# A change to a kernel

A Trainium2 kernel in raw Bass. Each change is traced through the code before it is run; then its result is given, and at the end why.

## The inputs

From the reference program:

~~~python
kernel_name = 'mk_vit_tower_cls_d1_tok_img768_r4_34ed23'
~~~

The reference program's inputs, by name, type and shape:

~~~text
x: float32 [16, 128, 128, 3]
cls_tok: float32 [1, 1, 192]
L0_tok_W: float32 [768, 192]
L0_tok_b: float32 [192]
L0_attn_Wq: float32 [12, 192, 16]
L0_attn_Wk: float32 [12, 192, 16]
L0_attn_Wv: float32 [12, 192, 16]
L0_attn_bq: float32 [12, 16]
L0_attn_bk: float32 [12, 16]
L0_attn_bv: float32 [12, 16]
L0_attn_Wo: float32 [192, 192]
L0_attn_bo: float32 [192]
L0_ffn_slot_params: float32 [192, 8, 4]
L0_ffn_scale: float32 []
L0_ffn_W_down: float32 [8, 192, 24]
L0_ffn_b_down: float32 [8, 24]
L0_ffn_W_up: float32 [8, 24, 192]
L0_ffn_b_up: float32 [8, 192]
~~~

## The kernel

This version passes the check below. Parts that the changes do not touch are left out, as marked.

~~~python
from contextlib import ExitStack
import concourse.bass as bass
from concourse import mybir
F32 = mybir.dt.float32
BF16 = mybir.dt.bfloat16
ALU = mybir.AluOpType
ACT = mybir.ActivationFunctionType
AX = mybir.AxisListType
B, NPATCH, D, PIX = 16, 64, 192, 768
HEADS, HD = 12, 16
TOK = NPATCH + 1
EXPERTS, SLOTS, HID = 8, 4, 24
NS = EXPERTS * SLOTS
PAIRS = B // 2
KC = 2
DC = D // KC
PC = PIX // 128
HC = HEADS // KC
HP = HEADS // 2
VW = 2 * HD + 2
QW = 32
NG = EXPERTS // 4
GROUPS = B // 4
EARLY_IMAGES = B - 4
ACT_HEADS = 3
SM_SCALE = HD ** -0.5
LN_EPS = 1e-5
L2_EPS = 1e-6
MASKED = -1e30
FIELDS_A = [("cls", D), ("btok", D), ("bo", D), ("bv", D), ("bq", KC), ("bk", KC), ("scale", 1)]
FIELDS_B = [("wq", KC * D), ("wk", KC * D), ("wv", KC * D)]
FIELDS_C = [("wo", KC * D), ("slots", KC * NS), ("wdown", KC * EXPERTS * QW), ("wup", NG * D), ("bdown", NG), ("bup", D)]
# ... lines 33 to 40 left out
def vit_tower_kernel(nc, xt, wtok, pack_a, pack_b, pack_c, out_tok, out_cls):
    with ExitStack() as ctx:
        def sb(name, shape, dt=F32):
            return ctx.enter_context(nc.sbuf_tensor(name, shape, dt))
        def sem(name):
            return ctx.enter_context(nc.semaphore(name))
        ident = sb("ident", [128, 128])
# ... lines 48 to 53 left out
        powers = sb("powers", [128, 3])
        halves = sb("halves", [DC, KC, SLOTS])
        wt = sb("wt", [128, PC, D])
# ... lines 57 to 78 left out
        xt_first = sb("xt_first", [128, PC, 128])
        xt_next = sb("xt_next", [128, PC, 128])
# ... lines 81 to 90 left out
        s_max = sb("s_max", [128, HEADS])
        s_sub = sb("s_sub", [128, HEADS, TOK])
        probs = sb("probs", [128, HEADS, NPATCH])
        probs_cls = sb("probs_cls", [128, HEADS])
        probs_t = sb("probs_t", [128, HP, 128])
        probs_cls_t = sb("probs_cls_t", [HEADS, 128])
# ... lines 97 to 99 left out
        ln2_bn = sb("ln2_bn", [128, 6])
        ln2_mv = sb("ln2_mv", [128, 2])
        ln2_s = sb("ln2_s", [128, 7])
        xn = sb("xn", [128, D])
        xn_t = sb("xn_t", [DC, KC, 129])
# ... lines 105 to 116 left out
        h_all = sb("h_all", [128, PAIRS, D])
# ... lines 118 to 129 left out
        cls_h = sb("cls_h", [64, D])
        c2_bn = sb("c2_bn", [64, 6])
        c2_mv = sb("c2_mv", [64, 2])
        c2_s = sb("c2_s", [64, 7])
        cls_xn = sb("cls_xn", [64, D])
        cls_xn_t = sb("cls_xn_t", [DC, KC, 64])
# ... lines 136 to 139 left out
        cc = sb("cc", [64, 4, NS])
        cls_comb_t = sb("cls_comb_t", [128, GROUPS, B])
        cls_out = sb("cls_out", [B, D])
        warm = sb("warm", [128, 1])
        bank = [ctx.enter_context(nc.psum_tensor(f"bank{i}", [128, 512], F32)) for i in (4, 5, 6, 7)]
        s_ps = ctx.enter_context(nc.psum_tensor("s_ps", [128, KC, 512], F32))
        pt_ps = ctx.enter_context(nc.psum_tensor("pt_ps", [128, 2, 512], F32))
        qx_ps, kl_ps, vm_ps, o_ps = bank
        cls_ps = pt_ps[:, 0, :]
        cls_end_ps = s_ps[:, 1, :]
        hid_ps = s_ps[:, 0, :]
        ys_bank = [s_ps[:, 1, :], pt_ps[:, 0, :], pt_ps[:, 1, :], s_ps[:, 0, :]]
        y_bank = [o_ps, pt_ps[:, 0, :], pt_ps[:, 1, :]]
        yc_ps = s_ps[:, 1, :]
        in_first, in_next, in_wt, in_a, in_b, in_c = (sem(n) for n in (
            "in_first", "in_next", "in_wt", "in_a", "in_b", "in_c"))
        const_a, hidden_zero, slot_step, cls_step = (sem(n) for n in ("const_a", "hidden_zero", "slot_step", "cls_step"))
        cls_values, cls_bo, cls_xn_col, slot_inv_ready = (sem(n) for n in (
            "cls_values", "cls_bo", "cls_xn_col", "slot_inv_ready"))
        (tok_done, ln1t_done, qk_done, v_done, s_done, pta_done, ptb_done, pv_done, ot_done, wo_done, xnt_done,
         ll_done, dc_done, xx_done) = (sem(n) for n in (
             "tok_done", "ln1t_done", "qk_done", "v_done", "s_done", "pta_done", "ptb_done", "pv_done", "ot_done",
# ... lines 162 to 173 left out
        hid_done, hid_ready, ys_done, ys_ready, y_done, y_ready, yc_done, yc_ready, out_sp, out_act = (sem(n) for n in (
            "hid_done", "hid_ready", "ys_done", "ys_ready", "y_done", "y_ready", "yc_done", "yc_ready",
            "out_sp", "out_act"))
        SLOT_STEPS = 10
        IDENT, POWERS, HEAD_MASK, CAUSAL, CLS_HEADS, SLOT_MASK, CONSTANTS = 2, 5, 8, 12, 15, 18, 23
        LN1_STEPS, LN2_STEPS = 5, 7
# ... lines 180 to 182 left out
        CLS = {name: i + 1 for i, name in enumerate(names)}
        def has(eng, s, n):
            if not isinstance(n, int) or n > 0:
                eng.wait_ge(s, n)
        def settled(eng):
            eng.sem_inc(passed, 1)
        def capped(n):
            return min(n, PAIRS) if isinstance(n, int) else n
        def all_slots(eng, run):
            def peeled(first, end):
                for t in range(first, end):
                    run(t, lambda k: 0 <= t + k < PAIRS)
            peeled(-2, 2)
            with eng.Fori(2, PAIRS - 2) as t:
                run(t, lambda k: True)
            peeled(PAIRS - 2, PAIRS - 1)
        block = ctx.enter_context(nc.Block())
        @block.sync
        def _(sp):
            sp.dma_start(wt[:, :, :], wtok).then_inc(in_wt, 16)
            sp.dma_start(xt_first[:, :, :], xt[0]).then_inc(in_first, 16)
            sp.dma_start(pb[:, :], pack_b).then_inc(in_b, 16)
            sp.dma_start(xt_next[:, :, :], xt[1]).then_inc(in_next, 16)
            sp.dma_start(pc[:, :], pack_c).then_inc(in_c, 16)
            with sp.Fori(2, PAIRS) as p:
                sp.wait_ge(tok_done, p)
                sp.dma_start(xt_next[:, :, :], xt[p]).then_inc(in_next, 16)
            for first, end in ((0, 3), (3, PAIRS - 2), (PAIRS - 1, PAIRS)):
                sp.wait_ge(y_ready, end)
                sp.dma_start(out_tok[:, first:end, :], h_all[:, first:end, :]).then_inc(out_sp, 16)
            sp.wait_ge(yc_ready, 1)
            sp.dma_start(out_cls, cls_out[:, :]).then_inc(out_sp, 16)
            sp.wait_ge(out_sp, 16 * 4)
        @block.gpsimd
        def _(pool):
# ... lines 218 to 248 left out
            def power(dst, src, exponents, step, n):
                pool.wait_ge(step, n)
                pool.tensor_tensor(dst, src, exponents, ALU.pow).then_inc(step, 1)
            def slot(t, there):
                early = isinstance(t, int)
                if early and t == -2:
                    power(c_rstd[:, 1:2], c_rstd[:, 0:1], powers[0:64, 0:1], cls_step, CLS["var_eps"])
                if early and t == -1:
                    power(slot_ss[:, :, :], slot_ss[:, :, :], halves[:, :, :], slot_step, 6)
                if there(-1):
                    power(ln2_s[:, 2:4], ln2_s[:, 0:2], powers[:, 1:3], ln2_step, LN2_STEPS * (t - 1) + 3)
                if there(2):
                    p = t + 2
                    power(ln1_rstd[:, 1:2], ln1_rstd[:, 0:1], powers[:, 0:1], ln1_step, LN1_STEPS * p + 3)
                    if early and p == 0:
                        pool.wait_ge(in_a, 16)
                    pool.wait_ge(h_ready, p + 1)
                    pool.tensor_tensor(h_all[:, p, :], h_tok[:, :], b_o, ALU.add).then_inc(hbo_ready, 1)
                if early and t == -1:
                    power(c2_s[:, 2:4], c2_s[:, 0:2], powers[0:64, 1:3], cls_step, CLS["norm2_3"])
                if there(-1):
                    p = t - 1
                    pool.wait_ge(disp_ready, p + 1)
                    has(pool, xx_done, p)
                    settled(pool)
                    pool.tensor_scalar(disp_cls[:, :], ident[0:64, 0:64], disp[:, 128:129], None,
                                       ALU.mult).then_inc(dcls_ready, 1)
# ... lines 276 to 279 left out
        def _(pe):
            mm, tr = pe.matmul, pe.transpose
            def two_transposes(dst, src, rows):
                for kc in range(KC):
                    last = tr(dst[0:DC, kc * rows:(kc + 1) * rows], src[0:rows, kc * DC:(kc + 1) * DC],
                              ident[0:rows, 0:rows])
                return last
            def two_chunks(dst, lhs, rhs, first=True):
                for kc in range(KC):
                    last = mm(dst, lhs(kc), rhs(kc), start=first and kc == 0, stop=kc == KC - 1)
                return last
            def cls_part(result):
                if result == "ln_turned":
                    pe.wait_ge(cls_step, CLS["ln"])
                    two_transposes(cls_ps, cls_ln, 64).then_inc(cls_step, 1)
                if result == "v_ps":
                    pe.wait_ge(in_b, 16)
                    pe.wait_ge(cls_step, CLS["ln_t"])
                    two_chunks(cls_ps[0:64, 0:D], lambda k: cls_ln_t[:, k, :], lambda k: w_v[:, k, :])\
                        .then_inc(cls_step, 1)
                if result == "v_turned":
                    pe.wait_ge(cls_step, CLS["v_heads"])
                    two_transposes(cls_ps, cls_v, 64).then_inc(cls_step, 1)
                if result == "wo_ps":
                    pe.wait_ge(in_c, 16)
                    pe.wait_ge(cls_step, CLS["v_t"])
                    two_chunks(cls_ps[0:64, 0:D], lambda k: cls_v_t[:, k, :], lambda k: w_o[:, k, :])\
                        .then_inc(cls_step, 1)
                if result == "xn_turned":
                    pe.wait_ge(cls_step, CLS["xn"])
                    two_transposes(cls_ps, cls_xn, 64).then_inc(cls_step, 1)
                if result == "logits":
                    two_chunks(cls_end_ps[0:64, 0:NS], lambda k: cls_xn_t[:, k, :], lambda k: slot_dirs[:, k, 0, :])\
                        .then_inc(cls_step, 1)
                if result == "comb_turned":
                    pe.wait_ge(cls_step, CLS["comb"])
                    tr(cls_end_ps[:, 0:64], cc[:, :, :].rearrange("p b s -> p (b s)"), ident[0:64, 0:64])\
                        .then_inc(cls_step, 1)
            def queries_and_keys(p):
                pe.wait_ge(ln1t_ready, p + 1)
                has(pe, combt_ready, p - 2)
                has(pe, dispt_ready, p - 2)
                has(pe, ctxt_ready, p - 1)
                for m in range(KC):
                    q_rhs = lambda k: ln1_t[:, k, :, 1:TOK]
                    k_rhs = lambda k: ln1_t[:, k, :, :]
                    two_chunks(qx_ps[0:DC, m * 128:(m + 1) * 128], lambda k: w_q[:, k, m * DC:(m + 1) * DC], q_rhs)
                    last = two_chunks(kl_ps[0:DC, m * 2 * TOK:(m + 1) * 2 * TOK],
                                      lambda k: w_k[:, k, m * DC:(m + 1) * DC], k_rhs)
                last.then_inc(qk_done, 1)
            def embedding(p, first=False):
                if first:
                    pe.wait_ge(in_wt, 16)
                    pe.wait_ge(in_first, 16)
                else:
                    pe.wait_ge(in_next, 16 * p)
                has(pe, slots_ready, p - 3)
                has(pe, v_ready, p - 1)
                x = xt_first if first else xt_next
                for c in range(PC):
                    last = mm(vm_ps[:, 0:D], x[:, c, :], wt[:, c, :], start=c == 0, stop=c == PC - 1)
                last.then_inc(tok_done, 1)
            def values(p):
                has(pe, h_ready, capped(p + 2))
                two_chunks(vm_ps[0:64, 0:D], lambda k: ln1_t[:, k, 0, 1:TOK], lambda k: w_v[:, k, :])
                two_chunks(vm_ps[64:128, 0:D], lambda k: ln1_t[:, k, 1, 1:TOK], lambda k: w_v[:, k, :])\
                    .then_inc(v_done, 1)
            def scores(p, m, early):
                if m == 0:
                    if early and p == 0:
                        pe.wait_ge(const_a, CAUSAL)
                    has(pe, ssub_ready, p)
                    pe.wait_ge(q_ready, p + 1)
                    pe.wait_ge(km_act_ready, p + 1)
                    pe.wait_ge(km_dve_ready, p + 1)
                dst = s_ps[:, m, 0:HC * TOK]
                mm(dst, ident_b[:, :], causal[:, :, :].rearrange("p h j -> p (h j)"), start=True, stop=False,
                   skip_group_check=True)
                for b in range(2):
                    last = mm(s_ps[64 * b:64 * b + 64, m, 0:HC * TOK], q_t[:, m, 64 * b:64 * b + 64],
                              k_heads[:, m, b, :, :].rearrange("d h j -> d (h j)"), start=False, stop=True,
                              skip_group_check=True)
                if m == KC - 1:
                    last.then_inc(s_done, 1)
            def turn_probs(p):
                pe.wait_ge(probs_ready, p + 1)
                has(pe, pta_ready, p)
                for i in range(4):
                    last = tr(pt_ps[:, 0, i * 128:(i + 1) * 128],
                              probs[:, 2 * i:2 * i + 2, :].rearrange("p h j -> p (h j)"), ident[:, :])
                last.then_inc(pta_done, 1)
                has(pe, ptb_ready, p)
                for i in range(4, HP):
                    tr(pt_ps[:, 1, (i - 4) * 128:(i - 3) * 128],
                       probs[:, 2 * i:2 * i + 2, :].rearrange("p h j -> p (h j)"), ident[:, :])
                tr(pt_ps[0:HEADS, 1, 256:384], probs_cls[:, :], ident[:, :]).then_inc(ptb_done, 1)
            def context(p, early):
                has(pe, h1_ready, p)
                pe.wait_ge(pta_ready, p + 1)
# ... lines 379 to 403 left out
            def turn_norm2(p):
                pe.wait_ge(ln2_step, LN2_STEPS * (p + 1))
                has(pe, q_ready, capped(p + 3))
                two_transposes(qx_ps, xn, 128).then_inc(xnt_done, 1)
            def logits(p, early):
                pe.wait_ge(xnt_ready, p + 1)
                has(pe, k_ready, capped(p + 3))
                if early and p == 0:
                    pe.wait_ge(cls_xn_col, 1)
                    pe.wait_ge(const_a, SLOT_MASK)
                    pe.wait_ge(slot_step, SLOT_STEPS)
                two_chunks(kl_ps[:, 0:NS], lambda k: xn_t[:, k, 0:128], lambda k: slot_dirs[:, k, 0, :])
                mm(kl_ps[0:64, 64:64 + 129], ident_b[0:64, 0:64], slot_mask[:, :], start=True, stop=False)
                two_chunks(kl_ps[0:64, 64:64 + 129],
                           lambda k: slot_dirs[:, k, :, :].rearrange("p b s -> p (b s)"),
                           lambda k: xn_t[:, k, :], first=False).then_inc(ll_done, 1)
            def turn_weights(p):
                pe.wait_ge(disp_ready, p + 1)
                pe.wait_ge(comb_ready, p + 1)
                settled(pe)
                tr(qx_ps[:, 128:256], comb[:, :, :, :].rearrange("p c b s -> p (c b s)"), ident[:, :])
                tr(qx_ps[:, 0:64], disp[:, 0:128], ident[0:64, 0:64]).then_inc(dc_done, 1)
            def slot_inputs(p):
                pe.wait_ge(dispt_ready, p + 1)
                pe.wait_ge(dcls_ready, p + 1)
                has(pe, v_ready, capped(p + 3))
                for kc in range(KC):
                    mm(vm_ps[0:DC, kc * 64:(kc + 1) * 64], xn[:, kc * DC:(kc + 1) * DC], disp_t[:, :],
                       start=True, stop=False)
                    last = mm(vm_ps[0:DC, kc * 64:(kc + 1) * 64], cls_xn[:, kc * DC:(kc + 1) * DC],
                              disp_cls[:, :], start=False, stop=True)
                last.then_inc(xx_done, 1)
            def slot(t, there):
                early = isinstance(t, int)
                if there(1):
                    queries_and_keys(t + 1)
                if early and t == -1:
                    cls_part("v_turned")
                if there(2):
                    embedding(t + 2, early and t == -2)
                if early and t == -2:
                    pe.wait_ge(const_a, IDENT)
                    cls_part("ln_turned")
                    cls_part("v_ps")
                if early and t == -1:
                    cls_part("wo_ps")
                if early and t == 0:
                    cls_part("xn_turned")
                if there(-1):
                    turn_norm2(t - 1)
                if there(0):
                    if early and t == 0:
                        pe.wait_ge(cls_xn_col, 1)
                    turn_probs(t)
                if there(-1):
                    logits(t - 1, early)
                if there(0):
                    context(t, early)
                if there(1):
                    values(t + 1)
                    scores(t + 1, 0, early)
                if there(-1):
                    turn_weights(t - 1)
                if there(0):
                    turn_context(t)
# ... lines 469 to 476 left out
            def hidden_units(images):
                for n in range(EXPERTS):
                    g, j = divmod(n, 4)
                    at = g * 64 + images.start * SLOTS
                    last = two_chunks(hid_ps[32 * j:32 * j + 32, at:at + len(images) * SLOTS],
                                      lambda k: w_down[:, k, n, :],
                                      lambda k: slots_t[:, k, images.start:images.stop, n * SLOTS:(n + 1) * SLOTS])
                last.then_inc(hid_done, 1)
# ... lines 485 to 499 left out
            def cls_outputs(c):
                pe.wait_ge(ys_ready, c + 1)
                last = mm(yc_ps[0:B, 0:D], cls_comb_t[:, c, :], y_slots[:, c, :], start=c == 0, stop=c == GROUPS - 1)
                if c == GROUPS - 1:
                    last.then_inc(yc_done, 1)
            all_slots(pe, slot)
            pe.wait_ge(ssub_ready, PAIRS)
            pe.wait_ge(slots_ready, EARLY_IMAGES // 2)
            hidden_units(range(0, EARLY_IMAGES))
            cls_part("logits")
# ... lines 510 to 519 left out
            pe.wait_ge(cls_step, CLS["comb_t"])
            for c in range(GROUPS - 1):
                slot_outputs(c)
            turn_norm2(PAIRS - 1)
            for p in range(2):
                token_outputs(p)
            logits(PAIRS - 1, True)
# ... lines 527 to 538 left out
            cls_outputs(GROUPS - 1)
        @block.vector
        def _(dve):
            dve.memset(v_pairs[:, :, :, :], 0.0).then_inc(slot_step, 1)
            dve.memset(comb[:, :, :, :], 0.0).then_inc(slot_step, 1)
            dve.memset(hidden[:, :, :, :, :], 0.0).then_inc(hidden_zero, 1)
            dve.wait_ge(slot_step, 2)
            dve.memset(v_pairs[0:64, :, :, 2 * HD:2 * HD + 1], 1.0).then_inc(slot_step, 1)
# ... lines 547 to 557 left out
            def cls_value():
                dve.wait_ge(cls_step, CLS["v_ps"])
                dve.tensor_tensor(cls_v[:, :], cls_ps[0:64, 0:D], b_v[0:64], ALU.add).then_inc(cls_step, 1)
                dve.wait_ge(cls_step, CLS["v"])
                dve.tensor_copy(cls_v_heads[:, :, 0:2 * HD], cls_v[0:HEADS].rearrange("h (p w) -> h p w", p=HP))\
                   .then_inc(cls_step, 1)
                dve.wait_ge(cls_step, CLS["v_heads"])
                dve.wait_ge(const_a, CLS_HEADS)
                dve.tensor_tensor(cls_v_heads[:, :, 0:2 * HD], cls_v_heads[:, :, 0:2 * HD],
                                  cls_head_mask[:, :, 0:2 * HD], ALU.mult)
                dve.tensor_copy(cls_v_heads[:, :, 2 * HD:VW], cls_head_mask[:, :, 2 * HD:VW])\
                   .then_inc(cls_values, 1)
            def norm2(bn, mv, s, src, dst, step, base):
                settled(dve)
                dve.bn_stats(bn[:, :], src).then_inc(step, 1)
                dve.wait_ge(step, base + 1)
                settled(dve)
                dve.bn_aggr(mv[:, :], bn[:, :]).then_inc(step, 1)
                dve.wait_ge(step, base + 2)
                dve.tensor_scalar(s[:, 0:1], mv[:, 1:2], LN_EPS, None, ALU.add)
                dve.tensor_scalar(s[:, 1:2], mv[:, 1:2], float(D), None, ALU.mult).then_inc(step, 1)
                dve.wait_ge(step, base + 4)
                dve.tensor_scalar(s[:, 4:5], s[:, 2:3], L2_EPS, s[:, 3:4], ALU.mult, ALU.add).then_inc(step, 1)
                dve.wait_ge(step, base + 5)
                dve.reciprocal(s[:, 5:6], s[:, 4:5]).then_inc(step, 1)
                dve.wait_ge(step, base + 6)
                dve.tensor_scalar(dst, src, mv[:, 0:1], s[:, 5:6], ALU.subtract, ALU.mult).then_inc(step, 1)
            def cls_output():
                dve.wait_ge(cls_step, CLS["wo_ps"])
                dve.tensor_tensor(cls_h[:, :], cls_ps[0:64, 0:D], b_o[0:64], ALU.add).then_inc(cls_bo, 1)
                dve.wait_ge(cls_bo, 1)
                dve.tensor_tensor(cls_h[:, :], cls_h[:, :], cls_in[0:64], ALU.add).then_inc(cls_step, 1)
                dve.wait_ge(cls_step, CLS["h"])
                norm2(c2_bn, c2_mv, c2_s, cls_h[:, :], cls_xn[:, :], cls_step, CLS["h"])
            def cls_largest_logit():
                dve.wait_ge(cls_step, CLS["logits"])
                dve.tensor_reduce(cc_max[:, :], cls_end_ps[0:64, 0:NS], AX.X, ALU.max, negate=True)\
                   .then_inc(cls_step, 1)
# ... lines 596 to 626 left out
                            slot_inv[:, k, :].unsqueeze(1).to_broadcast([DC, EXPERTS, SLOTS]), ALU.mult)
                last.then_inc(slot_step, 1)
            def largest_scores(p):
                dve.wait_ge(s_done, p + 1)
                src = s_ps[:, :, 0:HC * TOK].rearrange("p m (h j) -> p m h j", j=TOK)
                dve.tensor_reduce(s_max[:, :].rearrange("p (m h) -> p m h", m=KC), src, AX.X, ALU.max)\
                   .then_inc(smax_ready, 1)
                dve.wait_ge(smax_ready, p + 1)
                has(dve, probs_ready, p)
                for m in range(KC):
                    last = dve.tensor_tensor(
                        s_sub[:, m * HC:(m + 1) * HC, :], src[:, m],
                        s_max[:, m * HC:(m + 1) * HC].unsqueeze(2).to_broadcast([128, HC, TOK]), ALU.subtract)
                last.then_inc(ssub_ready, 1)
            def residual_and_norm2(p):
                dve.wait_ge(wo_done, p + 1)
                dve.wait_ge(hbo_ready, p + 1)
                dve.tensor_tensor(h_all[:, p, :], o_ps[:, 0:D], h_all[:, p, :], ALU.add).then_inc(h1_ready, 1)
                dve.wait_ge(h1_ready, p + 1)
                has(dve, xx_done, p)
                norm2(ln2_bn, ln2_mv, ln2_s, h_all[:, p, :], xn[:, :], ln2_step, LN2_STEPS * p)
            def spread_keys(p, early):
                dve.wait_ge(k_ready, p + 1)
                has(dve, s_done, p)
                if early and p == 0:
                    dve.wait_ge(const_a, HEAD_MASK)
                for h in range(ACT_HEADS, HC):
                    last = dve.tensor_scalar(k_heads[:, :, :, h, :],
                                             k_t[:, :, :].rearrange("d m (b j) -> d m b j", j=TOK),
                                             head_mask[:, h:h + 1], None, ALU.mult)
                last.then_inc(km_dve_ready, 1)
            def norm1_statistics(p):
                dve.wait_ge(tok_done, p + 1)
                has(dve, hbo_ready, p)
                has(dve, ln1_step, LN1_STEPS * p)
                dve.tensor_tensor(h_tok[:, :], vm_ps[:, 0:D], b_tok, ALU.add).then_inc(h_ready, 1)
                dve.wait_ge(h_ready, p + 1)
                dve.bn_stats(ln1_bn[:, :], h_tok[:, :]).then_inc(ln1_step, 1)
                dve.wait_ge(ln1_step, LN1_STEPS * p + 1)
                settled(dve)
                dve.bn_aggr(ln1_mv[:, :], ln1_bn[:, :]).then_inc(ln1_step, 1)
                dve.wait_ge(ln1_step, LN1_STEPS * p + 2)
                dve.tensor_scalar(ln1_rstd[:, 0:1], ln1_mv[:, 1:2], LN_EPS, None, ALU.add).then_inc(ln1_step, 1)
# ... lines 670 to 674 left out
            def largest_logits(p):
                dve.wait_ge(ll_done, p + 1)
                has(dve, cexp_ready, p)
                has(dve, dexp_ready, p)
                dve.tensor_reduce(c_max[:, :], kl_ps[:, 0:NS], AX.X, ALU.max, negate=True).then_inc(cmax_ready, 1)
                dve.tensor_reduce(d_max[:, :], kl_ps[0:64, 64:64 + 129], AX.X, ALU.max, negate=True)\
                   .then_inc(dmax_ready, 1)
# ... lines 682 to 718 left out
            def slot(t, there):
                early = isinstance(t, int)
                if early and t == -2:
                    cls_norm()
                if there(0):
                    largest_scores(t)
                if there(-1):
                    residual_and_norm2(t - 1)
                if there(1):
                    spread_keys(t + 1, early)
                if there(2):
                    norm1_statistics(t + 2)
                if there(-1):
                    largest_logits(t - 1)
                if there(2):
                    norm1(t + 2)
                if early and t == -2:
                    cls_value()
                    slot_directions()
                if early and t == -1:
                    cls_output()
                if there(-1):
                    routing_weights(t - 1)
                if there(0):
                    normalise_context(t)
                if there(1):
                    spread_values(t + 1)
# ... lines 746 to 775 left out
            dve.tensor_tensor(cls_out[:, :], yc_ps[0:B, 0:D], cls_h[0:B, :], ALU.add).then_inc(yc_ready, 1)
        @block.scalar
        def _(act):
            act.dma_start(pa[:, :], pack_a).then_inc(in_a, 16)
            def halves_of(ps, n):
                return ps[0:DC, 0:2 * n].rearrange("p (k r) -> p k r", k=KC)
            def exponentials(p):
                act.wait_ge(ssub_ready, p + 1)
                has(act, ptb_done, p)
                act.activation(probs[:, :, :], s_sub[:, :, 1:TOK], ACT.Exp, scale=SM_SCALE)
                act.activation(probs_cls[:, :], s_sub[:, :, 0], ACT.Exp, scale=SM_SCALE).then_inc(probs_ready, 1)
            def queries(p):
                act.wait_ge(qk_done, p + 1)
                has(act, s_done, p)
                for m in range(KC):
                    last = act.activation(q_t[:, m, :], qx_ps[0:DC, m * 128:(m + 1) * 128], ACT.Identity,
                                          bias=b_q[0:DC, m:m + 1])
                last.then_inc(q_ready, 1)
# ... lines 794 to 807 left out
            def turned_norm2(p):
                act.wait_ge(xnt_done, p + 1)
                has(act, ll_done, p)
                act.activation(xn_t[:, :, 0:128], halves_of(qx_ps, 128), ACT.Copy).then_inc(xnt_ready, 1)
            def turned_probs(p):
                act.wait_ge(pta_done, p + 1)
                has(act, pv_done, p)
                act.activation(probs_t[:, 0:4, :], pt_ps[:, 0, :].rearrange("p (i q) -> p i q", i=4),
                               ACT.Copy).then_inc(pta_ready, 1)
                act.wait_ge(ptb_done, p + 1)
                act.activation(probs_t[:, 4:HP, :], pt_ps[:, 1, 0:256].rearrange("p (i q) -> p i q", i=2), ACT.Copy)
                act.activation(probs_cls_t[:, :], pt_ps[0:HEADS, 1, 256:384], ACT.Copy).then_inc(ptb_ready, 1)
            def routing(p):
                act.wait_ge(cmax_ready, p + 1)
                act.wait_ge(dmax_ready, p + 1)
                has(act, comb_ready, p)
                act.activation(c_exp[:, :], kl_ps[:, 0:NS], ACT.Exp, bias=c_max[:, 0:1],
                               accum_out=c_sum[:, 0:1]).then_inc(cexp_ready, 1)
                has(act, disp_ready, p)
                act.activation(d_exp[:, :], kl_ps[0:64, 64:64 + 129], ACT.Exp, bias=d_max[:, 0:1],
                               accum_out=d_sum[:, 0:1]).then_inc(dexp_ready, 1)
            def turned_weights(p):
                act.wait_ge(dc_done, p + 1)
                has(act, xx_done, p)
                act.activation(disp_t[:, :], qx_ps[:, 0:64], ACT.Copy).then_inc(dispt_ready, 1)
                act.activation(comb_t[:, p, :], qx_ps[:, 128:256], ACT.Copy).then_inc(combt_ready, 1)
            def turned_context(p):
                act.wait_ge(ot_done, p + 1)
                has(act, wo_done, p)
                act.activation(ctx_t[:, :, :], halves_of(kl_ps, 128), ACT.Copy).then_inc(ctxt_ready, 1)
# ... lines 838 to 845 left out
            def slot_inputs(p):
                act.wait_ge(xx_done, p + 1)
                act.activation(slots_t[:, :, bass.ds(2 * p, 2), :].rearrange("d k b s -> d k (b s)"),
                               halves_of(vm_ps, 64), ACT.Copy).then_inc(slots_ready, 1)
            def slot(t, there):
# ... lines 851 to 860 left out
                if early and t == -1:
                    act.wait_ge(cls_step, CLS["v_turned"])
                    act.activation(cls_v_t[:, :, :], halves_of(cls_ps, 64), ACT.Copy).then_inc(cls_step, 1)
                if early and t == 0:
                    act.wait_ge(cls_step, CLS["xn_turned"])
                    act.activation(cls_xn_t[:, :, :], halves_of(cls_ps, 64), ACT.Copy).then_inc(cls_step, 1)
                    act.activation(xn_t[:, :, 128:129], halves_of(cls_ps, 64)[:, :, 0:1], ACT.Copy)\
                       .then_inc(cls_xn_col, 1)
                if there(-1):
                    turned_norm2(t - 1)
                if there(0):
                    turned_probs(t)
                if there(-1):
                    routing(t - 1)
                    turned_weights(t - 1)
                if there(0):
                    turned_context(t)
                if there(2):
                    turned_norm1(t + 2)
                if there(-1):
                    slot_inputs(t - 1)
            def hidden_units(images):
                for n in range(EXPERTS):
                    g, j = divmod(n, 4)
                    rows = slice(32 * j, 32 * j + 32)
                    at = g * 64 + images.start * SLOTS
                    act.activation(hidden[rows, g, images.start:images.stop, n, :],
                                   hid_ps[rows, at:at + len(images) * SLOTS].rearrange("p (b s) -> p b s", s=SLOTS),
                                   ACT.Gelu, bias=b_down[rows, g:g + 1]).then_inc(hid_ready, 1)
# ... lines 890 to 893 left out
            act.wait_ge(cls_step, CLS["max"])
            act.activation(cc_exp[:, :], cls_end_ps[0:64, 0:NS], ACT.Exp, bias=cc_max[:, 0:1],
                           accum_out=cc_sum[:, 0:1]).then_inc(cls_step, 1)
            routing(PAIRS - 2)
            turned_context(PAIRS - 1)
            turned_weights(PAIRS - 2)
            slot_inputs(PAIRS - 2)
            act.wait_ge(hid_done, 1)
            act.wait_ge(hidden_zero, 1)
            hidden_units(range(0, EARLY_IMAGES))
            turned_norm2(PAIRS - 1)
            routing(PAIRS - 1)
            turned_weights(PAIRS - 1)
            slot_inputs(PAIRS - 1)
            act.wait_ge(hid_done, 2)
            hidden_units(range(EARLY_IMAGES, B))
            act.wait_ge(y_ready, PAIRS - 1)
# ... lines 911 to 920 left out
def kernel(**inputs):
# ... lines 922 to 928 left out
    wt = a["tok_W"].reshape(PC, 128, D).transpose(1, 0, 2)
# ... lines 930 to 953 left out
    for name, v in (("xt", x), ("wtok", wt), ("pack_a", pack_a), ("pack_b", pack_b), ("pack_c", pack_c)):
        arrays[name] = np.ascontiguousarray(v)
        args.append(nc.dram_tensor(name, arrays[name].shape, F32, kind="ExternalInput").ap())
    args.append(nc.dram_tensor("out_tok", (128, PAIRS, D), F32, kind="ExternalOutput").ap())
    args.append(nc.dram_tensor("out_cls", (B, D), F32, kind="ExternalOutput").ap())
# ... lines 959 to 965 left out
~~~

## The check

Each version is built for the chip and then run in the instruction-level simulator with its race detector on. The run must end, and the outputs must be finite and agree with the reference within bounds. A version can fail by a data race, a semaphore race, a deadlock, NaN or inf, wrong values, a read of memory that it has not written, or a refusal by the build. The simulator fills memory that was never written with NaN and refuses most reads of bytes that still belong to an earlier tile.

## Change 1, to the kernel above

~~~diff
--- before.py
+++ after.py
@@ -17,6 +17,7 @@
 PC = PIX // 128
 HC = HEADS // KC
 HP = HEADS // 2
+HPC = HP // KC
 VW = 2 * HD + 2
 QW = 32
 NG = EXPERTS // 4
@@ -140,7 +141,8 @@
         cc = sb("cc", [64, 4, NS])
         cls_comb_t = sb("cls_comb_t", [128, GROUPS, B])
         cls_out = sb("cls_out", [B, D])
-        warm = sb("warm", [128, 1])
+        idle = sb("idle", [128, 2 * 128], BF16)
+        table = sb("table", [128, 1])
         bank = [ctx.enter_context(nc.psum_tensor(f"bank{i}", [128, 512], F32)) for i in (4, 5, 6, 7)]
         s_ps = ctx.enter_context(nc.psum_tensor("s_ps", [128, KC, 512], F32))
         pt_ps = ctx.enter_context(nc.psum_tensor("pt_ps", [128, 2, 512], F32))
@@ -151,11 +153,11 @@
         ys_bank = [s_ps[:, 1, :], pt_ps[:, 0, :], pt_ps[:, 1, :], s_ps[:, 0, :]]
         y_bank = [o_ps, pt_ps[:, 0, :], pt_ps[:, 1, :]]
         yc_ps = s_ps[:, 1, :]
-        in_first, in_next, in_wt, in_a, in_b, in_c = (sem(n) for n in (
-            "in_first", "in_next", "in_wt", "in_a", "in_b", "in_c"))
+        in_next, in_a, in_b, in_c = (sem(n) for n in ("in_next", "in_a", "in_b", "in_c"))
+        in_first, in_wt = [sem("in_first_0"), sem("in_first_1")], [sem("in_wt_0"), sem("in_wt_1")]
         const_a, hidden_zero, slot_step, cls_step = (sem(n) for n in ("const_a", "hidden_zero", "slot_step", "cls_step"))
-        cls_values, cls_bo, cls_xn_col, slot_inv_ready = (sem(n) for n in (
-            "cls_values", "cls_bo", "cls_xn_col", "slot_inv_ready"))
+        idle_ready, cls_values, cls_bo, cls_xn_col, slot_inv_ready = (sem(n) for n in (
+            "idle_ready", "cls_values", "cls_bo", "cls_xn_col", "slot_inv_ready"))
         (tok_done, ln1t_done, qk_done, v_done, s_done, pta_done, ptb_done, pv_done, ot_done, wo_done, xnt_done,
          ll_done, dc_done, xx_done) = (sem(n) for n in (
              "tok_done", "ln1t_done", "qk_done", "v_done", "s_done", "pta_done", "ptb_done", "pv_done", "ot_done",
@@ -196,13 +198,14 @@
             with eng.Fori(2, PAIRS - 2) as t:
                 run(t, lambda k: True)
             peeled(PAIRS - 2, PAIRS - 1)
+        PC_PARTS = [slice(0, 2), slice(2, PC)]
         block = ctx.enter_context(nc.Block())
         @block.sync
         def _(sp):
-            sp.dma_start(wt[:, :, :], wtok).then_inc(in_wt, 16)
-            sp.dma_start(xt_first[:, :, :], xt[0]).then_inc(in_first, 16)
+            for i, part in enumerate(PC_PARTS):
+                sp.dma_start(wt[:, part, :], wtok[:, part, :]).then_inc(in_wt[i], 16)
+            sp.dma_start(xt_next[:, :, :], xt[1]).then_inc(in_next, 16)
             sp.dma_start(pb[:, :], pack_b).then_inc(in_b, 16)
-            sp.dma_start(xt_next[:, :, :], xt[1]).then_inc(in_next, 16)
             sp.dma_start(pc[:, :], pack_c).then_inc(in_c, 16)
             with sp.Fori(2, PAIRS) as p:
                 sp.wait_ge(tok_done, p)
@@ -255,6 +258,8 @@
                     power(c_rstd[:, 1:2], c_rstd[:, 0:1], powers[0:64, 0:1], cls_step, CLS["var_eps"])
                 if early and t == -1:
                     power(slot_ss[:, :, :], slot_ss[:, :, :], halves[:, :, :], slot_step, 6)
+                if early and t == 0:
+                    power(c2_s[:, 2:4], c2_s[:, 0:2], powers[0:64, 1:3], cls_step, CLS["norm2_3"])
                 if there(-1):
                     power(ln2_s[:, 2:4], ln2_s[:, 0:2], powers[:, 1:3], ln2_step, LN2_STEPS * (t - 1) + 3)
                 if there(2):
@@ -264,8 +269,6 @@
                         pool.wait_ge(in_a, 16)
                     pool.wait_ge(h_ready, p + 1)
                     pool.tensor_tensor(h_all[:, p, :], h_tok[:, :], b_o, ALU.add).then_inc(hbo_ready, 1)
-                if early and t == -1:
-                    power(c2_s[:, 2:4], c2_s[:, 0:2], powers[0:64, 1:3], cls_step, CLS["norm2_3"])
                 if there(-1):
                     p = t - 1
                     pool.wait_ge(disp_ready, p + 1)
@@ -307,7 +310,8 @@
                         .then_inc(cls_step, 1)
                 if result == "xn_turned":
                     pe.wait_ge(cls_step, CLS["xn"])
-                    two_transposes(cls_ps, cls_xn, 64).then_inc(cls_step, 1)
+                    pe.wait_ge(q_ready, 2)
+                    two_transposes(qx_ps, cls_xn, 64).then_inc(cls_step, 1)
                 if result == "logits":
                     two_chunks(cls_end_ps[0:64, 0:NS], lambda k: cls_xn_t[:, k, :], lambda k: slot_dirs[:, k, 0, :])\
                         .then_inc(cls_step, 1)
@@ -328,15 +332,16 @@
                                       lambda k: w_k[:, k, m * DC:(m + 1) * DC], k_rhs)
                 last.then_inc(qk_done, 1)
             def embedding(p, first=False):
-                if first:
-                    pe.wait_ge(in_wt, 16)
-                    pe.wait_ge(in_first, 16)
-                else:
+                if not first:
                     pe.wait_ge(in_next, 16 * p)
                 has(pe, slots_ready, p - 3)
                 has(pe, v_ready, p - 1)
                 x = xt_first if first else xt_next
                 for c in range(PC):
+                    for i, part in enumerate(PC_PARTS):
+                        if first and c == part.start:
+                            pe.wait_ge(in_wt[i], 16)
+                            pe.wait_ge(in_first[i], 16)
                     last = mm(vm_ps[:, 0:D], x[:, c, :], wt[:, c, :], start=c == 0, stop=c == PC - 1)
                 last.then_inc(tok_done, 1)
             def values(p):
@@ -348,10 +353,10 @@
                 if m == 0:
                     if early and p == 0:
                         pe.wait_ge(const_a, CAUSAL)
-                    has(pe, ssub_ready, p)
                     pe.wait_ge(q_ready, p + 1)
                     pe.wait_ge(km_act_ready, p + 1)
                     pe.wait_ge(km_dve_ready, p + 1)
+                has(pe, ssub_ready, KC * (p - 1) + m + 1)
                 dst = s_ps[:, m, 0:HC * TOK]
                 mm(dst, ident_b[:, :], causal[:, :, :].rearrange("p h j -> p (h j)"), start=True, stop=False,
                    skip_group_check=True)
@@ -359,20 +364,18 @@
                     last = mm(s_ps[64 * b:64 * b + 64, m, 0:HC * TOK], q_t[:, m, 64 * b:64 * b + 64],
                               k_heads[:, m, b, :, :].rearrange("d h j -> d (h j)"), start=False, stop=True,
                               skip_group_check=True)
-                if m == KC - 1:
-                    last.then_inc(s_done, 1)
+                last.then_inc(s_done, 1)
             def turn_probs(p):
-                pe.wait_ge(probs_ready, p + 1)
-                has(pe, pta_ready, p)
-                for i in range(4):
-                    last = tr(pt_ps[:, 0, i * 128:(i + 1) * 128],
-                              probs[:, 2 * i:2 * i + 2, :].rearrange("p h j -> p (h j)"), ident[:, :])
-                last.then_inc(pta_done, 1)
-                has(pe, ptb_ready, p)
-                for i in range(4, HP):
-                    tr(pt_ps[:, 1, (i - 4) * 128:(i - 3) * 128],
-                       probs[:, 2 * i:2 * i + 2, :].rearrange("p h j -> p (h j)"), ident[:, :])
-                tr(pt_ps[0:HEADS, 1, 256:384], probs_cls[:, :], ident[:, :]).then_inc(ptb_done, 1)
+                for m, (turned, copied) in enumerate(((pta_done, pta_ready), (ptb_done, ptb_ready))):
+                    pe.wait_ge(probs_ready, KC * p + m + 1)
+                    has(pe, copied, p)
+                    for i in range(HPC):
+                        h = m * HC + 2 * i
+                        last = tr(pt_ps[:, m, i * 128:(i + 1) * 128],
+                                  probs[:, h:h + 2, :].rearrange("p h j -> p (h j)"), ident[:, :])
+                    if m == KC - 1:
+                        last = tr(pt_ps[0:HEADS, m, HPC * 128:(HPC + 1) * 128], probs_cls[:, :], ident[:, :])
+                    last.then_inc(turned, 1)
             def context(p, early):
                 has(pe, h1_ready, p)
                 pe.wait_ge(pta_ready, p + 1)
@@ -435,25 +438,24 @@
                 last.then_inc(xx_done, 1)
             def slot(t, there):
                 early = isinstance(t, int)
+                if early and t == 1:
+                    pe.wait_ge(cls_xn_col, 1)
                 if there(1):
                     queries_and_keys(t + 1)
                 if early and t == -1:
                     cls_part("v_turned")
-                if there(2):
+                if there(2) and not (early and t == -1):
                     embedding(t + 2, early and t == -2)
                 if early and t == -2:
                     pe.wait_ge(const_a, IDENT)
                     cls_part("ln_turned")
+                    embedding(1)
                     cls_part("v_ps")
                 if early and t == -1:
                     cls_part("wo_ps")
-                if early and t == 0:
-                    cls_part("xn_turned")
                 if there(-1):
                     turn_norm2(t - 1)
                 if there(0):
-                    if early and t == 0:
-                        pe.wait_ge(cls_xn_col, 1)
                     turn_probs(t)
                 if there(-1):
                     logits(t - 1, early)
@@ -462,6 +464,8 @@
                 if there(1):
                     values(t + 1)
                     scores(t + 1, 0, early)
+                if early and t == 0:
+                    cls_part("xn_turned")
                 if there(-1):
                     turn_weights(t - 1)
                 if there(0):
@@ -503,7 +507,7 @@
                 if c == GROUPS - 1:
                     last.then_inc(yc_done, 1)
             all_slots(pe, slot)
-            pe.wait_ge(ssub_ready, PAIRS)
+            pe.wait_ge(ssub_ready, KC * PAIRS)
             pe.wait_ge(slots_ready, EARLY_IMAGES // 2)
             hidden_units(range(0, EARLY_IMAGES))
             cls_part("logits")
@@ -539,6 +543,8 @@
             cls_outputs(GROUPS - 1)
         @block.vector
         def _(dve):
+            dve.memset(table[:, :], 0.0)
+            dve.memset(idle[:, :], 0.0).then_inc(idle_ready, 1)
             dve.memset(v_pairs[:, :, :, :], 0.0).then_inc(slot_step, 1)
             dve.memset(comb[:, :, :, :], 0.0).then_inc(slot_step, 1)
             dve.memset(hidden[:, :, :, :, :], 0.0).then_inc(hidden_zero, 1)
@@ -567,7 +573,7 @@
                                   cls_head_mask[:, :, 0:2 * HD], ALU.mult)
                 dve.tensor_copy(cls_v_heads[:, :, 2 * HD:VW], cls_head_mask[:, :, 2 * HD:VW])\
                    .then_inc(cls_values, 1)
-            def norm2(bn, mv, s, src, dst, step, base):
+            def norm2_variance(bn, mv, s, src, step, base):
                 settled(dve)
                 dve.bn_stats(bn[:, :], src).then_inc(step, 1)
                 dve.wait_ge(step, base + 1)
@@ -576,6 +582,7 @@
                 dve.wait_ge(step, base + 2)
                 dve.tensor_scalar(s[:, 0:1], mv[:, 1:2], LN_EPS, None, ALU.add)
                 dve.tensor_scalar(s[:, 1:2], mv[:, 1:2], float(D), None, ALU.mult).then_inc(step, 1)
+            def norm2_scaled(mv, s, src, dst, step, base):
                 dve.wait_ge(step, base + 4)
                 dve.tensor_scalar(s[:, 4:5], s[:, 2:3], L2_EPS, s[:, 3:4], ALU.mult, ALU.add).then_inc(step, 1)
                 dve.wait_ge(step, base + 5)
@@ -588,7 +595,9 @@
                 dve.wait_ge(cls_bo, 1)
                 dve.tensor_tensor(cls_h[:, :], cls_h[:, :], cls_in[0:64], ALU.add).then_inc(cls_step, 1)
                 dve.wait_ge(cls_step, CLS["h"])
-                norm2(c2_bn, c2_mv, c2_s, cls_h[:, :], cls_xn[:, :], cls_step, CLS["h"])
+                norm2_variance(c2_bn, c2_mv, c2_s, cls_h[:, :], cls_step, CLS["h"])
+            def cls_norm2():
+                norm2_scaled(c2_mv, c2_s, cls_h[:, :], cls_xn[:, :], cls_step, CLS["h"])
             def cls_largest_logit():
                 dve.wait_ge(cls_step, CLS["logits"])
                 dve.tensor_reduce(cc_max[:, :], cls_end_ps[0:64, 0:NS], AX.X, ALU.max, negate=True)\
@@ -627,27 +636,28 @@
                             slot_inv[:, k, :].unsqueeze(1).to_broadcast([DC, EXPERTS, SLOTS]), ALU.mult)
                 last.then_inc(slot_step, 1)
             def largest_scores(p):
-                dve.wait_ge(s_done, p + 1)
                 src = s_ps[:, :, 0:HC * TOK].rearrange("p m (h j) -> p m h j", j=TOK)
-                dve.tensor_reduce(s_max[:, :].rearrange("p (m h) -> p m h", m=KC), src, AX.X, ALU.max)\
-                   .then_inc(smax_ready, 1)
-                dve.wait_ge(smax_ready, p + 1)
-                has(dve, probs_ready, p)
                 for m in range(KC):
-                    last = dve.tensor_tensor(
+                    dve.wait_ge(s_done, KC * p + m + 1)
+                    dve.tensor_reduce(s_max[:, m * HC:(m + 1) * HC], src[:, m], AX.X, ALU.max).then_inc(smax_ready, 1)
+                for m in range(KC):
+                    dve.wait_ge(smax_ready, KC * p + m + 1)
+                    has(dve, probs_ready, KC * (p - 1) + m + 1)
+                    dve.tensor_tensor(
                         s_sub[:, m * HC:(m + 1) * HC, :], src[:, m],
-                        s_max[:, m * HC:(m + 1) * HC].unsqueeze(2).to_broadcast([128, HC, TOK]), ALU.subtract)
-                last.then_inc(ssub_ready, 1)
+                        s_max[:, m * HC:(m + 1) * HC].unsqueeze(2).to_broadcast([128, HC, TOK]), ALU.subtract)\
+                       .then_inc(ssub_ready, 1)
             def residual_and_norm2(p):
                 dve.wait_ge(wo_done, p + 1)
                 dve.wait_ge(hbo_ready, p + 1)
                 dve.tensor_tensor(h_all[:, p, :], o_ps[:, 0:D], h_all[:, p, :], ALU.add).then_inc(h1_ready, 1)
                 dve.wait_ge(h1_ready, p + 1)
                 has(dve, xx_done, p)
-                norm2(ln2_bn, ln2_mv, ln2_s, h_all[:, p, :], xn[:, :], ln2_step, LN2_STEPS * p)
+                norm2_variance(ln2_bn, ln2_mv, ln2_s, h_all[:, p, :], ln2_step, LN2_STEPS * p)
+                norm2_scaled(ln2_mv, ln2_s, h_all[:, p, :], xn[:, :], ln2_step, LN2_STEPS * p)
             def spread_keys(p, early):
                 dve.wait_ge(k_ready, p + 1)
-                has(dve, s_done, p)
+                has(dve, s_done, KC * p)
                 if early and p == 0:
                     dve.wait_ge(const_a, HEAD_MASK)
                 for h in range(ACT_HEADS, HC):
@@ -724,10 +734,14 @@
                     largest_scores(t)
                 if there(-1):
                     residual_and_norm2(t - 1)
+                if early and t == 0:
+                    cls_output()
                 if there(1):
                     spread_keys(t + 1, early)
                 if there(2):
                     norm1_statistics(t + 2)
+                if early and t == 0:
+                    cls_norm2()
                 if there(-1):
                     largest_logits(t - 1)
                 if there(2):
@@ -735,8 +749,6 @@
                 if early and t == -2:
                     cls_value()
                     slot_directions()
-                if early and t == -1:
-                    cls_output()
                 if there(-1):
                     routing_weights(t - 1)
                 if there(0):
@@ -776,17 +788,26 @@
             dve.tensor_tensor(cls_out[:, :], yc_ps[0:B, 0:D], cls_h[0:B, :], ALU.add).then_inc(yc_ready, 1)
         @block.scalar
         def _(act):
+            for i, part in enumerate(PC_PARTS):
+                act.dma_start(xt_first[:, part, :], xt[0, :, part, :]).then_inc(in_first[i], 16)
             act.dma_start(pa[:, :], pack_a).then_inc(in_a, 16)
+            def load_table(function):
+                act.wait_ge(idle_ready, 1)
+                act.activation(table[:, :], table[:, :], function)
             def halves_of(ps, n):
                 return ps[0:DC, 0:2 * n].rearrange("p (k r) -> p k r", k=KC)
             def exponentials(p):
-                act.wait_ge(ssub_ready, p + 1)
                 has(act, ptb_done, p)
-                act.activation(probs[:, :, :], s_sub[:, :, 1:TOK], ACT.Exp, scale=SM_SCALE)
-                act.activation(probs_cls[:, :], s_sub[:, :, 0], ACT.Exp, scale=SM_SCALE).then_inc(probs_ready, 1)
+                for m in range(KC):
+                    heads = slice(m * HC, (m + 1) * HC)
+                    act.wait_ge(ssub_ready, KC * p + m + 1)
+                    last = act.activation(probs[:, heads, :], s_sub[:, heads, 1:TOK], ACT.Exp, scale=SM_SCALE)
+                    if m == KC - 1:
+                        last = act.activation(probs_cls[:, :], s_sub[:, :, 0], ACT.Exp, scale=SM_SCALE)
+                    last.then_inc(probs_ready, 1)
             def queries(p):
                 act.wait_ge(qk_done, p + 1)
-                has(act, s_done, p)
+                has(act, s_done, KC * p)
                 for m in range(KC):
                     last = act.activation(q_t[:, m, :], qx_ps[0:DC, m * 128:(m + 1) * 128], ACT.Identity,
                                           bias=b_q[0:DC, m:m + 1])
@@ -812,11 +833,11 @@
             def turned_probs(p):
                 act.wait_ge(pta_done, p + 1)
                 has(act, pv_done, p)
-                act.activation(probs_t[:, 0:4, :], pt_ps[:, 0, :].rearrange("p (i q) -> p i q", i=4),
-                               ACT.Copy).then_inc(pta_ready, 1)
+                turned = pt_ps[:, :, 0:HPC * 128].rearrange("p m (i q) -> p m i q", i=HPC)
+                act.activation(probs_t[:, 0:HPC, :], turned[:, 0], ACT.Copy).then_inc(pta_ready, 1)
                 act.wait_ge(ptb_done, p + 1)
-                act.activation(probs_t[:, 4:HP, :], pt_ps[:, 1, 0:256].rearrange("p (i q) -> p i q", i=2), ACT.Copy)
-                act.activation(probs_cls_t[:, :], pt_ps[0:HEADS, 1, 256:384], ACT.Copy).then_inc(ptb_ready, 1)
+                act.activation(probs_cls_t[:, :], pt_ps[0:HEADS, 1, HPC * 128:(HPC + 1) * 128], ACT.Copy)
+                act.activation(probs_t[:, HPC:HP, :], turned[:, 1], ACT.Copy).then_inc(ptb_ready, 1)
             def routing(p):
                 act.wait_ge(cmax_ready, p + 1)
                 act.wait_ge(dmax_ready, p + 1)
@@ -861,11 +882,6 @@
                 if early and t == -1:
                     act.wait_ge(cls_step, CLS["v_turned"])
                     act.activation(cls_v_t[:, :, :], halves_of(cls_ps, 64), ACT.Copy).then_inc(cls_step, 1)
-                if early and t == 0:
-                    act.wait_ge(cls_step, CLS["xn_turned"])
-                    act.activation(cls_xn_t[:, :, :], halves_of(cls_ps, 64), ACT.Copy).then_inc(cls_step, 1)
-                    act.activation(xn_t[:, :, 128:129], halves_of(cls_ps, 64)[:, :, 0:1], ACT.Copy)\
-                       .then_inc(cls_xn_col, 1)
                 if there(-1):
                     turned_norm2(t - 1)
                 if there(0):
@@ -873,6 +889,11 @@
                 if there(-1):
                     routing(t - 1)
                     turned_weights(t - 1)
+                if early and t == 0:
+                    act.wait_ge(cls_step, CLS["xn_turned"])
+                    act.activation(cls_xn_t[:, :, :], halves_of(qx_ps, 64), ACT.Copy).then_inc(cls_step, 1)
+                    act.activation(xn_t[:, :, 128:129], halves_of(qx_ps, 64)[:, :, 0:1], ACT.Copy)\
+                       .then_inc(cls_xn_col, 1)
                 if there(0):
                     turned_context(t)
                 if there(2):
@@ -894,15 +915,17 @@
             act.wait_ge(cls_step, CLS["max"])
             act.activation(cc_exp[:, :], cls_end_ps[0:64, 0:NS], ACT.Exp, bias=cc_max[:, 0:1],
                            accum_out=cc_sum[:, 0:1]).then_inc(cls_step, 1)
+            act.wait_ge(hid_done, 1)
+            act.wait_ge(hidden_zero, 1)
+            hidden_units(range(0, EARLY_IMAGES))
+            load_table(ACT.Exp)
             routing(PAIRS - 2)
             turned_context(PAIRS - 1)
             turned_weights(PAIRS - 2)
             slot_inputs(PAIRS - 2)
-            act.wait_ge(hid_done, 1)
-            act.wait_ge(hidden_zero, 1)
-            hidden_units(range(0, EARLY_IMAGES))
             turned_norm2(PAIRS - 1)
             routing(PAIRS - 1)
+            load_table(ACT.Gelu)
             turned_weights(PAIRS - 1)
             slot_inputs(PAIRS - 1)
             act.wait_ge(hid_done, 2)
~~~

### Trace

1. Hunks in order.
- `HPC = 3`; `warm` replaced by `idle` (bf16) and `table`.
- `in_first`, `in_wt` become two semaphores each; `idle_ready` is added.
- Sync: `wt` loads in two parts; `xt_first` moves to the scalar queue.
- Pool: the `c2_s` power moves from t=-1 to t=0.
- PE: `xn_turned` now goes to `qx_ps`, late in t=0. `embedding(1)` moves into t=-2. `s_done`, `ssub_ready`, `smax_ready`, `probs_ready` now count two per pair. `turn_probs` puts three heads-pairs in each `pt_ps` bank. The `cls_xn_col` wait before `turn_probs(0)` goes away and one appears at t=1.
- DVE: memsets of `table`, `idle`; norm2 is split; `cls_output` moves from t=-1 to t=0, followed by `cls_norm2`; `largest_scores` is by halves.
- ACT: exponentials by halves, `load_table`, `probs_t` split 3/3, cls copies from `qx_ps`, tail reordered.

2. Input loads. `PC_PARTS` is 0:2 and 2:6. The first embedding waits `in_wt[0]`, `in_first[0]` at c=0 and index 1 at c=2. Each of these DMAs has its own semaphore, so 16 means that its bytes have landed. `xt_next` for p=1 reaches 16; the loop's p=2 reload waits `tok_done` 2, which is after `embedding(1)`. These loads are covered.

3. Does anything protect `vm_ps` between `embedding(0)` and the moved `embedding(1)`? PE at t=-2 runs `embedding(0)` (`tok_done`=1), then `pe.wait_ge(const_a, IDENT)`, then `ln_turned` with `pe.wait_ge(cls_step, CLS["ln"])`, then `embedding(1)`. Its waits are `pe.wait_ge(in_next, 16)`, `has(pe, slots_ready, -2)` and `has(pe, v_ready, 0)`; the last two emit nothing. It writes `vm_ps[:, 0:D]` with start at c=0.
The reader of pair 0 is DVE: `dve.wait_ge(tok_done, 1)`, then `h_tok <- vm_ps + b_tok` with `h_ready` 1. In DVE's slot -2, `cls_norm()` is called before `norm1_statistics(0)`. The body of `cls_norm` and the step names are left out. By its name and place, the `ln` step is complete before the `vm_ps` read, so waiting for it orders nothing after that read. No wait for `h_ready` 1 stands before `embedding(1)`.
Formerly `embedding(1)` followed `queries_and_keys(0)`, whose `ln1t_ready` 1 is downstream of `h_ready` 1. The move lost that edge. This is a write-after-read on one PSUM bank with no order, and the Trainium skill's PSUM page says that TensorE writing a bank and quadrant while VectorE reads it is a collision.

4. Is the same true of later trips? `embedding(2)` at t=0 comes after `queries_and_keys(1)`, which waits `ln1t_ready` 2, and it waits `v_ready` 1. In the middle trip, t=3, `embedding(5)` follows `ln1t_ready` 5. The last, `embedding(7)` at t=5, follows `ln1t_ready` 7. Only p=1 is exposed.

5. The cls result in `cls_ps`, which is `pt_ps[:, 0, :]`. PE writes `wo_ps` at t=-1. DVE now reads it in `cls_output()` at t=0: `cls_h <- cls_ps[0:64, 0:D] + b_o`, after `largest_scores(0)` in DVE order. What keeps `turn_probs(0)` off that bank? Its m=0 part waits `probs_ready` 1 and `has(pe, pta_ready, 0)`, which is empty. `probs_ready` 1 comes from ACT after `ssub_ready` 1, which DVE gives inside `largest_scores(0)`, ahead of the `cls_output` read.
Other waits PE passed before: `ln1t_ready` 2 (norm of pair 1, DVE slot -1) and `v_ready` 1 (`spread_values(0)`, slot -1). Both lie before the read. The old `pe.wait_ge(cls_xn_col, 1)` in front of `turn_probs(0)` is deleted; the new ones sit at t=1 and after `scores(1, 0)`. So PE may overwrite columns 0 to 383 of bank 0 while or before DVE reads columns 0 to 191 on partitions 0 to 63. For this second race, in the printed lines, ACT's `exponentials(0)` is all that stands between them, and it is not ordered with the read.

6. Halved score counts. `scores(p, m)` waits `ssub_ready` 2(p-1)+m+1: for p=1, 1 and 2; for p=7, 13 and 14, each the subtract that read that bank. DVE's waits on `s_done` are 1, 2 for p=0 and 15, 16 for p=7. The PE tail waits 16 = `KC * PAIRS`.
`probs_cls` reads column 0 of both `s_sub` halves, yet the m=0 subtract of p waits only `probs_ready` 2p-1. Could it overwrite early? DVE has by then waited `s_done` 2p+2, and `scores(p, 0)` follows `turn_probs(p-1)`, which waited `probs_ready` 2p. That chain orders it. Counts for ACT's `keys` are in left-out lines and stay unjudged.

7. `turn_probs` layout. Three blocks are 384 columns, the cls turn fills 384:512, and ACT reads the same ranges: h=0,2,4 and 6,8,10. The reads match, all within one bank.

8. Deadlock question at t=0. PE reaches `xn_turned` after `scores(1, 0)`. It needs `xn`, from `cls_norm2` after `norm1_statistics(2)`, which needs `tok_done` 3; `embedding(2)` was issued earlier. The Pool power of `c2_s` is first in its slot and needs only `cls_output`. `context(0)` needs ACT's `turned_probs(0)`, placed before ACT's `xn_turned` wait. No cycle is seen.
In `qx_ps`, `xn_turned` waits `q_ready` 2, and t=1 waits `cls_xn_col` 1 before `queries_and_keys(2)` writes it. That bank is safe.

9. ACT tail and new buffers. `table` is zeroed before `idle`, whose increment `load_table` awaits, on the strict FIFO DVE. `hidden_units` early needs `hid_done` 1, and PE gets there with `slots_ready` 6 from ACT's t=6 slot. Any use of `idle`, or of the old name `warm`, in omitted lines is not visible.

10. Weighing. Step 5 shows an unordered PSUM write against a read, certain for a happens-before detector on every schedule. Step 3 shows another, met earlier, resting on `cls_norm` ending before `norm1_statistics(0)`. Wrong values or a stale cls row could follow, but the race report would come first. No build refusal or hang was found. The forecast is a data race, first on `vm_ps` in slot -2, otherwise on `pt_ps` bank 0 in slot 0.

Verdict before the run: it fails with a data race (chance of passing: 6 in 100).

### Result

The version failed with a data race.

~~~text
PsumBankConflict: PSUM bank conflict (core 0): PE WRITE(bank6) and the earlier DVE READ(bank6) both use PSUM bank 2, partitions 0-31, and nothing orders them: the earlier instruction is DVE instruction #12 and engine PE is only synchronized with DVE instructions through #11.
Prior Instruction I-862 : DVE TensorTensor wait:S[tok_done]>=1 out=[dt.float32@h_tok_set:[[192, 128], [1, 192]]] in=[dt.float32@bank6_set:[[512, 128], [1, 192]], dt.float32@pa_set+192:[[773, 128], [1, 192]]] op=AluOpType.add  update:S[h_ready]++1
Current Instruction I-233 :  PE Matmult wait:S[in_next]>=16 out=[dt.float32@bank6_set:[[512, 128], [1, 192]]] in=[dt.float32@wt_set:[[1152, 128], [1, 192]], dt.float32@xt_next_set:[[768, 128], [1, 128]]] start_tensor_calc=True stop_tensor_calc=False tile_size=(128, 128) tile_position=(0, 0) 
~~~

## Trying a fix

Step 3 found this fault: PE I-233, the `in_next` >= 16 matmul, overwrites `bank6` while DVE #12 (I-862), signalling `h_ready`, reads it; PE knows DVE only through #11. `embedding(1)` needs `h_ready` 1. Step 5's `cls_ps` race remains: `turn_probs(0)` needs `cls_bo` 1.

~~~diff
--- before.py
+++ after.py
@@ -450,4 +450,5 @@
                     pe.wait_ge(const_a, IDENT)
                     cls_part("ln_turned")
+                    pe.wait_ge(h_ready, 1)
                     embedding(1)
                     cls_part("v_ps")
@@ -457,4 +458,6 @@
                     turn_norm2(t - 1)
                 if there(0):
+                    if early and t == 0:
+                        pe.wait_ge(cls_bo, 1)
                     turn_probs(t)
                 if there(-1):
~~~

`h_ready` 1 rides on the very read of `vm_ps`, and `cls_bo` 1 on the read of `cls_ps`, so both overwrites become ordered. Neither wait closes a cycle: the first needs only `tok_done` 1, the second `wo_ps` and the scores of pair 0, all issued by PE earlier. The remaining risk is in left-out lines: likely waits in `context` on the new 3/3 split, or old counts of a halved semaphore. A pass is more likely than not. Chance of passing: 80 in 100.

The patched version failed with a data race.

~~~text
PsumBankConflict: PSUM bank conflict (core 0): PE WRITE(bank4) and the earlier Activation READ(bank4) both use PSUM bank 0, partitions 0-31, and nothing orders them: the earlier instruction is Activation instruction #187 and engine PE is only synchronized with Activation instructions through #186. Two engines may not access one 2048-byte PSUM bank within the same 32-partition quadrant at the same time, reads included and whether or not their bytes overlap (here partitions 0-127 on Activation and 0-95 on PE): the bank is one single-ported RAM per partition and the hardware does not arbitrate. On trn2 the NEFF runs to completion and NRT reports TRAINIUM_NC_ERROR_TYPE_PSUM_COLLISION (NRT_EXEC_COMPLETED_WITH_ERR, code 1004), a colliding read can return corrupted data and a colliding Activation or DVE write is mostly dropped; measured for every pairing of a PE write, an Activation read or write and a DVE read or write in one block, clean across quadrants and across banks. Order the two with a semaphore wait, or put them on different banks. (neuron-cc's scheduler fences such pairs, in a pa
~~~

### A second try, on top of the first

The `vm_ps` conflict is gone and a fault it hid now shows; the message's end is cut. `bank4` is `qx_ps`. ACT reads it on partitions 0-127 in `turned_weights`: first for `dispt_ready`, then for `combt_ready`; PE writes 0-95 in `two_transposes`. So ACT #186 and #187 are likely these two copies for pair 6: `slot_inputs(6)` waits `dispt_ready` 7, nothing printed waits `combt_ready` 7 before `turn_norm2(PAIRS - 1)`. Formerly ACT ran `turned_weights(PAIRS - 2)` before `hidden_units(range(0, EARLY_IMAGES))`, whose `hid_ready` the left-out `slot_outputs` likely awaits; change 1 moved it behind. In the slots, `queries_and_keys` supplies the count. The repair must order this transpose after the second copy; a wait there keeps the new ACT order.

~~~diff
--- before.py
+++ after.py
@@ -528,4 +528,5 @@
             for c in range(GROUPS - 1):
                 slot_outputs(c)
+            pe.wait_ge(combt_ready, PAIRS - 1)
             turn_norm2(PAIRS - 1)
             for p in range(2):
~~~

`combt_ready` 7 comes from the second `qx_ps` copy of pair 6, so the transpose follows it. ACT reaches that copy before `turned_norm2(PAIRS - 1)`, needing only earlier PE work, so no cycle appears. The other moved reads, of `kl_ps` and `vm_ps`, precede `xnt_ready` 8, which `logits(PAIRS - 1, True)` awaits. A left-out tail line that relied on the old order remains the risk; a pass is likely. Chance of passing: 84 in 100.

The patched version passed the check.

The pass confirms that the three waits suffice in the simulator; the patched version was not run on a chip. They cure the faults and give up overlap of the overwrites with the reads. No run tested `cls_bo` alone; the roles of #186, #187 and `slot_outputs` were guesses at left-out lines. "Needs only `tok_done` 1" omits `cls_norm()`, earlier on DVE; the list for `cls_bo` 1 omits DVE's earlier `norm1_statistics(1)`, which awaits `tok_done` 2, also from earlier PE work; "needing only earlier PE work" omits `cmax_ready` and `dmax_ready`, raised by DVE.

## Why change 1 failed

The rule for the first fault comes from the message: accesses by two engines to one PSUM bank and partition quadrant need an order. Before the change, `embedding(1)` ran in slot -1 behind `queries_and_keys(0)`, whose `ln1t_ready` 1 comes only after the norm has consumed `h_tok`.

The second run falls under the same rule, and its message adds that reads count and that the bytes need not overlap. A wait protects a bank only against reads that precede the awaited increment: `dispt_ready` 7 rides on the first of two `qx_ps` copies and says nothing of the second. Before the change, the early `hid_ready` increments came after both copies in ACT's queue; the wait for them that likely protected the transpose is left out.

A chip could be harmed too: the PSUM page says that a TensorE write beside a VectorE or ScalarE read in one bank and quadrant raises `PSUM_COLLISION` and mostly gives the reader wrong data. The matmul could also replace pair 0's embedding before it is read.

The trace in hindsight. The forecast before the first run was right: a data race, first on `vm_ps`. Step 3 decided it. It assumed that the unprinted `cls_norm` ends before that read; the message's "through #11" against #12 agrees.

Step 5's second race, on `cls_ps`, was never reported, because the first fault stopped the version and the first try mended both. By the printed lines it is real: `probs_ready` 1 does not depend on the read in `cls_output`. One detail of step 5 is wrong: the change adds a `cls_xn_col` wait at t=1 only. After `scores(1, 0)` it puts `cls_part("xn_turned")`, which waits on `cls_step` and `q_ready` 2.

The counts in steps 4 and 6 recompute correctly. Step 9 left the reordered ACT tail largely untested, so step 8's "That bank is safe" holds around t=0 and not for the whole change. The second run showed the gap on that very bank, `qx_ps`: ACT's `turned_weights(PAIRS - 2)` still reads columns 128 to 255 into `comb_t` when `turn_norm2(PAIRS - 1)` may write columns 0 to 255. The `ln2_step` 56 that PE awaits follows `xx_done` 7, and that follows `dispt_ready` 7 but not `combt_ready` 7. Part of the PE tail is not printed; the pass of the patched version, which adds that wait, supports this reading.

To carry over. When a PSUM-writing call is moved to an earlier slot of a peeled pipeline, evaluate its waits at the moved trip, drop those that ask for 0 or less, and check that those left, directly or through a chain of other waits, order the write after every earlier access by another engine to that bank and partition quadrant. When accesses by the other engine are moved later instead, make the same check for every later access by another engine, reads included, to each bank and partition quadrant they use.
